# Perceiver kernel: retimed projection and tail steps, filler matmuls that keep TensorE warm in the closing tail, and a down projection accumulated gate by gate

A Trainium2 kernel in raw Bass, reviewed for correctness before it was run.

## The reference

~~~python
import numpy as np
import jax
import jax.numpy as jnp
def _softmax(x, axis=-1):
    return jax.nn.softmax(x, axis=axis)
def _gelu(x):
    return jax.nn.gelu(x, approximate=True)
def _silu(x):
    return jax.nn.silu(x)
def _sigmoid(x):
    return jax.nn.sigmoid(x)
def _layernorm(x, axis=-1, eps=1e-05):
    m = jnp.mean(x, axis=axis, keepdims=True)
    v = jnp.var(x, axis=axis, keepdims=True)
    return (x - m) / jnp.sqrt(v + eps)
def _scatter_add(tgt, idx, src, axis=0):
    return tgt.at[idx].add(src)
def _segment_sum(src, seg, n):
    return jax.ops.segment_sum(src, seg, n)
kernel_name = 'mk_perceiver_d1_seqx_r4_095fae'
def setup_inputs(seed: int=0):
    np.random.seed(seed)
    _w = jnp.asarray
    def _rec_inputs():
        import jax
        import jax.numpy as jnp
        _rk = jax.random.key(seed)
        x = -0.0002928 + 1 * jax.random.normal(jax.random.fold_in(_rk, 1), (4, 256, 256), jnp.float32)
        _lenS = 256 - jax.random.randint(jax.random.fold_in(_rk, 7), (4,), 0, max(1, 256 // 4) + 1, jnp.int32)
        _lenS2 = 4096 - jax.random.randint(jax.random.fold_in(_rk, 8), (4,), 0, max(1, 4096 // 4) + 1, jnp.int32)
        _ctx_1024P = jax.random.normal(jax.random.fold_in(_rk, 11), (4, 16, 256), jnp.float32)
        _ctx_1024c = jax.random.dirichlet(jax.random.fold_in(_rk, 511), 0.3 * jnp.ones((16,), jnp.float32), (4, 4096))
        _ctx_1024t = jnp.einsum('bsk,bkd->bsd', _ctx_1024c, _ctx_1024P)
        _ctx_1024t = _ctx_1024t * jax.lax.rsqrt(jnp.mean(jnp.square(_ctx_1024t)) + 1e-12) * 0.953939
        ctx_1024 = -1.39393e-06 + 0.999914 * (_ctx_1024t + 0.3 * jax.random.normal(jax.random.fold_in(_rk, 611), (4, 4096, 256), jnp.float32))
        return (x, ctx_1024)
    x, ctx_1024 = _rec_inputs()
    def _L0_xattn_setup():
        import jax, jax.numpy as jnp
        import numpy as np
        D_MODEL = 256
        N_HEADS = 16
        D_HEAD = D_MODEL // N_HEADS
        key = jax.random.key(seed)
        ks = jax.random.split(key, 11)
        B, T = (2, 512)
        s = 1.0 / np.sqrt(D_MODEL)
        return {'query': jax.random.normal(ks[0], (B, T, D_MODEL), dtype=jnp.float32), 'key': jax.random.normal(ks[1], (B, T, D_MODEL), dtype=jnp.float32), 'value': jax.random.normal(ks[2], (B, T, D_MODEL), dtype=jnp.float32), 'Wq': jax.random.normal(ks[3], (D_MODEL, D_MODEL), dtype=jnp.float32) * s, 'bq': jnp.zeros((D_MODEL,), dtype=jnp.float32), 'Wk': jax.random.normal(ks[4], (D_MODEL, D_MODEL), dtype=jnp.float32) * s, 'bk': jnp.zeros((D_MODEL,), dtype=jnp.float32), 'Wv': jax.random.normal(ks[5], (D_MODEL, D_MODEL), dtype=jnp.float32) * s, 'bv': jnp.zeros((D_MODEL,), dtype=jnp.float32), 'Wh': jax.random.normal(ks[6], (D_MODEL, D_MODEL), dtype=jnp.float32) * s, 'bh': jnp.zeros((D_MODEL,), dtype=jnp.float32)}
    _L0_xattn_all = _L0_xattn_setup()
    _L0_xattn_in = {k: v for k, v in _L0_xattn_all.items() if k in ('Wq', 'bq', 'Wk', 'bk', 'Wv', 'bv', 'Wh', 'bh')}
    del _L0_xattn_all
    def _L0_attn_setup():
        import jax, jax.numpy as jnp
        import numpy as np
        EMBED = 256
        HEADS = 16
        HD = EMBED // HEADS
        M = 32
        R = 2
        EPS = 1e-06
        C_CONST = 2.0 + EPS
        CHUNK = 128
        def _features(x, omega, quad_nodes, quad_weights):
            B, H, T, D = x.shape
            xn = x / jnp.maximum(jnp.linalg.norm(x, axis=-1, keepdims=True), 1e-12)
            proj = jnp.einsum('bhtd,rhdm->rbhtm', xn, omega)
            s = quad_nodes[:, None, None, None, None]
            sqrt_2s = jnp.sqrt(2.0 * jnp.maximum(s, 0.0))
            arg = jnp.clip(proj * sqrt_2s - s, -20.0, 20.0)
            feat = jnp.exp(arg) / np.sqrt(M).astype(np.float32)
            feat = feat * jnp.sqrt(jnp.maximum(quad_weights, 0.0))[:, None, None, None, None]
            return jnp.transpose(feat, (1, 2, 3, 0, 4)).reshape(B, H, T, R * M)
        key = jax.random.key(seed)
        ks = jax.random.split(key, 4)
        B, T = (2, 512)
        x = jax.random.normal(ks[0], (B, T, EMBED), jnp.float32)
        Wqkv = jax.random.normal(ks[1], (EMBED, 3 * EMBED), jnp.float32) * 0.02
        bqkv = jnp.zeros((3 * EMBED,), jnp.float32)
        Wout = jax.random.normal(ks[2], (EMBED, EMBED), jnp.float32) * 0.02
        bout = jnp.zeros((EMBED,), jnp.float32)
        omega = jax.random.normal(ks[3], (R, HEADS, HD, M), jnp.float32)
        nodes, weights = np.polynomial.laguerre.laggauss(R)
        quad_nodes = jnp.asarray(nodes / C_CONST, jnp.float32)
        quad_weights = jnp.asarray(weights * (C_CONST / 4.0), jnp.float32)
        return {'x': x, 'Wqkv': Wqkv, 'bqkv': bqkv, 'Wout': Wout, 'bout': bout, 'omega': omega, 'quad_nodes': quad_nodes, 'quad_weights': quad_weights}
    _L0_attn_all = _L0_attn_setup()
    _L0_attn_in = {k: v for k, v in _L0_attn_all.items() if k in ('Wqkv', 'bqkv', 'Wout', 'bout', 'omega', 'quad_nodes', 'quad_weights')}
    del _L0_attn_all
    def _L0_ffn_setup():
        import jax, jax.numpy as jnp
        import numpy as np
        DIM = 256
        HIDDEN = 768
        SCALE = 1.0 / 127.0
        def _dequant(w_int, dtype):
            return w_int.astype(dtype) * jnp.asarray(SCALE, dtype)
        key = jax.random.key(seed)
        k_x, k_g, k_u, k_d = jax.random.split(key, 4)
        x = jax.random.normal(k_x, (4, 512, DIM), dtype=jnp.float32)
        w_gate = jax.random.randint(k_g, (HIDDEN, DIM), -127, 128, dtype=jnp.int32)
        w_up = jax.random.randint(k_u, (HIDDEN, DIM), -127, 128, dtype=jnp.int32)
        w_down = jax.random.randint(k_d, (DIM, HIDDEN), -127, 128, dtype=jnp.int32)
        return {'x': x, 'w_gate': w_gate, 'w_up': w_up, 'w_down': w_down}
    _L0_ffn_all = _L0_ffn_setup()
    _L0_ffn_in = {k: v for k, v in _L0_ffn_all.items() if k in ('w_gate', 'w_up', 'w_down')}
    del _L0_ffn_all
    return {'x': x, 'ctx_1024': ctx_1024, 'L0_xattn_Wq': _L0_xattn_in['Wq'], 'L0_xattn_bq': _L0_xattn_in['bq'], 'L0_xattn_Wk': _L0_xattn_in['Wk'], 'L0_xattn_bk': _L0_xattn_in['bk'], 'L0_xattn_Wv': _L0_xattn_in['Wv'], 'L0_xattn_bv': _L0_xattn_in['bv'], 'L0_xattn_Wh': _L0_xattn_in['Wh'], 'L0_xattn_bh': _L0_xattn_in['bh'], 'L0_attn_Wqkv': _L0_attn_in['Wqkv'], 'L0_attn_bqkv': _L0_attn_in['bqkv'], 'L0_attn_Wout': _L0_attn_in['Wout'], 'L0_attn_bout': _L0_attn_in['bout'], 'L0_attn_omega': _L0_attn_in['omega'], 'L0_attn_quad_nodes': _L0_attn_in['quad_nodes'], 'L0_attn_quad_weights': _L0_attn_in['quad_weights'], 'L0_ffn_w_gate': _L0_ffn_in['w_gate'], 'L0_ffn_w_up': _L0_ffn_in['w_up'], 'L0_ffn_w_down': _L0_ffn_in['w_down']}
def reference(x, ctx_1024, L0_xattn_Wq, L0_xattn_bq, L0_xattn_Wk, L0_xattn_bk, L0_xattn_Wv, L0_xattn_bv, L0_xattn_Wh, L0_xattn_bh, L0_attn_Wqkv, L0_attn_bqkv, L0_attn_Wout, L0_attn_bout, L0_attn_omega, L0_attn_quad_nodes, L0_attn_quad_weights, L0_ffn_w_gate, L0_ffn_w_up, L0_ffn_w_down):
    import jax
    import jax.numpy as jnp
    def _L0_xattn_ref(query, key, value, Wq, bq, Wk, bk, Wv, bv, Wh, bh):
        import jax, jax.numpy as jnp
        import numpy as np
        D_MODEL = 256
        N_HEADS = 16
        D_HEAD = D_MODEL // N_HEADS
        B, T_src, _ = query.shape
        T_dst = key.shape[1]
        Q = query @ Wq.T + bq
        K = key @ Wk.T + bk
        V = value @ Wv.T + bv
        Q = Q.reshape(B, T_src, N_HEADS, D_HEAD).transpose(0, 2, 1, 3)
        K = K.reshape(B, T_dst, N_HEADS, D_HEAD).transpose(0, 2, 1, 3)
        V = V.reshape(B, T_dst, N_HEADS, D_HEAD).transpose(0, 2, 1, 3)
        dot = jnp.einsum('bhsd,bhtd->bhst', Q, K) / np.sqrt(D_HEAD)
        scores = jax.nn.softmax(dot, axis=-1)
        out = jnp.einsum('bhst,bhtd->bhsd', scores, V)
        out = out.reshape(B, T_src, D_MODEL)
        return out @ Wh.T + bh
    def _L0_attn_ref(x, Wqkv, bqkv, Wout, bout, omega, quad_nodes, quad_weights):
        import jax, jax.numpy as jnp
        import numpy as np
        EMBED = 256
        HEADS = 16
        HD = EMBED // HEADS
        M = 32
        R = 2
        EPS = 1e-06
        C_CONST = 2.0 + EPS
        CHUNK = 128
        def _features(x, omega, quad_nodes, quad_weights):
            B, H, T, D = x.shape
            xn = x / jnp.maximum(jnp.linalg.norm(x, axis=-1, keepdims=True), 1e-12)
            proj = jnp.einsum('bhtd,rhdm->rbhtm', xn, omega)
            s = quad_nodes[:, None, None, None, None]
            sqrt_2s = jnp.sqrt(2.0 * jnp.maximum(s, 0.0))
            arg = jnp.clip(proj * sqrt_2s - s, -20.0, 20.0)
            feat = jnp.exp(arg) / np.sqrt(M).astype(np.float32)
            feat = feat * jnp.sqrt(jnp.maximum(quad_weights, 0.0))[:, None, None, None, None]
            return jnp.transpose(feat, (1, 2, 3, 0, 4)).reshape(B, H, T, R * M)
        B, T, C = x.shape
        qkv = x @ Wqkv + bqkv
        q, k, v = jnp.split(qkv, 3, axis=-1)
        resh = lambda t: t.reshape(B, T, HEADS, HD).transpose(0, 2, 1, 3)
        q, k, v = (resh(q), resh(k), resh(v))
        qf = _features(q, omega, quad_nodes, quad_weights)
        kf = _features(k, omega, quad_nodes, quad_weights)
        Fd = R * M
        nc = T // CHUNK
        to_chunks = lambda t, last: t.reshape(B, HEADS, nc, CHUNK, last).transpose(2, 0, 1, 3, 4)
        qc = to_chunks(qf, Fd)
        kc = to_chunks(kf, Fd)
        vc = to_chunks(v, HD)
        def step(carry, inp):
            kv_state, k_state = carry
            q_ch, k_ch, v_ch = inp
            kv_prod = jnp.einsum('bhtf,bhtd->bhtfd', k_ch, v_ch)
            kv_cur = jnp.cumsum(kv_prod, axis=2) + kv_state[:, :, None]
            k_cur = jnp.cumsum(k_ch, axis=2) + k_state[:, :, None]
            ctx = jnp.einsum('bhtf,bhtfd->bhtd', q_ch, kv_cur)
            den = jnp.maximum(jnp.einsum('bhtf,bhtf->bht', q_ch, k_cur), 1e-06)
            out_ch = ctx / den[..., None]
            return ((kv_cur[:, :, -1], k_cur[:, :, -1]), out_ch)
        init = (jnp.zeros((B, HEADS, Fd, HD), jnp.float32), jnp.zeros((B, HEADS, Fd), jnp.float32))
        _, outs = jax.lax.scan(step, init, (qc, kc, vc))
        out = outs.transpose(1, 2, 0, 3, 4).reshape(B, HEADS, T, HD)
        out = out.transpose(0, 2, 1, 3).reshape(B, T, C)
        return out @ Wout + bout
    def _L0_ffn_ref(x, w_gate, w_up, w_down):
        import jax, jax.numpy as jnp
        import numpy as np
        DIM = 256
        HIDDEN = 768
        SCALE = 1.0 / 127.0
        def _dequant(w_int, dtype):
            return w_int.astype(dtype) * jnp.asarray(SCALE, dtype)
        wg = _dequant(w_gate, x.dtype)
        wu = _dequant(w_up, x.dtype)
        wd = _dequant(w_down, x.dtype)
        gate = jnp.einsum('bsd,hd->bsh', x, wg)
        up = jnp.einsum('bsd,hd->bsh', x, wu)
        h = jax.nn.silu(gate) * up
        return jnp.einsum('bsh,dh->bsd', h, wd)
    x = x + _L0_xattn_ref(_layernorm(x, axis=-1), ctx_1024, ctx_1024, L0_xattn_Wq, L0_xattn_bq, L0_xattn_Wk, L0_xattn_bk, L0_xattn_Wv, L0_xattn_bv, L0_xattn_Wh, L0_xattn_bh)
    x = x + _L0_attn_ref(_layernorm(x, axis=-1), L0_attn_Wqkv, L0_attn_bqkv, L0_attn_Wout, L0_attn_bout, L0_attn_omega, L0_attn_quad_nodes, L0_attn_quad_weights)
    x = x + _L0_ffn_ref(_layernorm(x, axis=-1), L0_ffn_w_gate, L0_ffn_w_up, L0_ffn_w_down)
    return x
_drawn_inputs = setup_inputs
def setup_inputs(seed=0):
    import zlib
    import numpy as np
    out = dict(_drawn_inputs(seed))
    spreads = {'L0_xattn_bq': (0.0, 0.284),
     'L0_xattn_bk': (0.0, 0.8),
     'L0_xattn_bv': (0.0, 0.1),
     'L0_xattn_bh': (0.0, 0.1),
     'L0_attn_bqkv': (0.0, 0.1),
     'L0_attn_bout': (0.0, 0.1)}
    factors = {'L0_attn_omega': 8.0, 'L0_attn_quad_nodes': 4.231, 'L0_attn_quad_weights': 5.546}
    for name, (base, spread) in spreads.items():
        noise = np.random.default_rng([zlib.crc32(name.encode()), seed]).standard_normal(out[name].shape)
        drawn = base * np.exp(spread * noise) if base else spread * noise
        out[name] = jnp.asarray(drawn.astype(out[name].dtype))
    for name, factor in factors.items():
        out[name] = (out[name] * factor).astype(out[name].dtype)
    return out
~~~

## The kernel before

This version passed the check below.

Parts that the change does not touch are left out, as marked.

~~~python
import concourse.bass as bass
from concourse import mybir
from contextlib import ExitStack
FP32 = mybir.dt.float32
FP32R = mybir.dt.float32r
BF16 = mybir.dt.bfloat16
INT32 = mybir.dt.int32
ALU = mybir.AluOpType
ACT = mybir.ActivationFunctionType
AX = mybir.AxisListType
B, S, D = 4, 256, 256
T = 4096
H = 16
DH = D // H
P = 128
CI = D // P
ST = S // P
CH = 512
NCH = T // CH
TT = CH // P
GH = 4
G = H // GH
STEPS = TT * G
M, R = 32, 2
F = R * M
HID = 768
HB = HID // P
EPS = 1e-5
QUANT = 1.0 / 127.0
KEY_PART = (0, 0, 0, 1, 1, 2)
QUERY_PART = (0, 1, 2, 0, 1, 0)
SLOTS = len(KEY_PART)
STACK = SLOTS * DH
LAG = 2
NPROB = 4
BANKS_ALONE = 4
SAMPLE = 64
DEN_LEAST, DEN_MOST = 2.0 ** -40, 2.0 ** 40
UNITS = {0: ("k", 0, 0), 1: ("k", 0, 1), 4: ("k", 1, 0), 5: ("k", 1, 1),
         8: ("v", 0, 0), 10: ("v", 1, 0), 12: ("v", 2, 0), 14: ("v", 3, 0)}
PROLOGUE = ["ln0", ("k", 0, 0), ("k", 0, 1), "ln0T", ("k", 1, 0), ("k", 1, 1), "q", "kbd",
            "max0", ("v", 0, 0), "max1", ("v", 1, 0), "max2", ("v", 2, 0), "max3", ("v", 3, 0), "maxT"]
SPLIT, SPLIT_LAST = 7, 13
VECTOR_ONLY = (*(f"gate{k}" for k in range(HB)), "ln0", "kbd", "qcopy", "qcopy0", "fullmax", "o", "ss0", "ss1", "norm0", "norm1")
HEAD = ["ln0", "ln0T", "q", "kbd", "max0", "max1", "max2", "max3", "maxT", "qcopy"]
HEAD_GENERAL = ["ln0", "ln0T", "q", "qcopy0", "fullmax", "maxT", "qcopy"]
TAIL_STEPS = [("o", 0), ("oT0", 1), ("oT1", 1), ("yT", 11), ("wh", 1), ("ln1T", 4), ("qk0", 1), ("ss0", 0),
              ("qk1", 1), ("ss1", 0), ("v", 1), ("norm0", 3), ("norm1", 4), ("qkT0", 0), ("qkT1", 1), ("feat0", 1), ("feat1", 1)]
for _g in range(G):
    TAIL_STEPS += [(f"feat{2 * _g + 1}", 1)] if _g else []
    TAIL_STEPS += [(f"A{4 * _g}", 1 if _g else 2), (f"A{4 * _g + 1}", 1)]
    TAIL_STEPS += [(f"feat{2 * _g + 2}", 1)] if _g < G - 1 else []
    TAIL_STEPS += [(f"A{4 * _g + 2}", 1), (f"A{4 * _g + 3}", 1), (f"pv{_g}", 1)]
TAIL_STEPS += [("o2T0", 1), ("o2T1", 1), ("y2T", 1), ("wout", 1), ("ln2T", 4)]
for _k in range(HB):
    TAIL_STEPS += [(f"gu{_k}", 2), (f"gate{_k}", 1)]
TAIL_STEPS += [("down", 2)]
TAIL = [name for name, _ in TAIL_STEPS]
KEYS_STEPS = (2, 6, 7)
def spread(stages):
    at, step = {}, 0
    for name, behind in stages:
        step += behind
        while step % STEPS in KEYS_STEPS and behind:
            step += 1
        at[name] = step
    return at
AT = spread(TAIL_STEPS)
NORMALISED = TAIL.index("oT1") + 1
FEATS = [f"feat{p}" for p in range(H // 2)]
GATES = [f"gu{k}" for k in range(HB)]
HEAD_AT = {"ln0": 110, "ln0T": 113, "q": 115, "kbd": 119, "max0": 120, "max1": 121, "max2": 122, "max3": 123,
           "maxT": 124}
HEAD_AT_FIRST = {**HEAD_AT, "ln0": 112, "ln0T": 114, "q": 116}
ACT_BEHIND = {**{n: 2 for n in FEATS}, **{n: 1 for n in GATES}}
NEEDS = {"maxT": "max3", "oT0": "o", "oT1": "o", "qk1": "ln1T", "v": "ln1T", "qkT0": "norm0", "qkT1": "norm1",
         **{n: "qkT1" for n in FEATS}, **{f"A{h}": "qkT1" for h in range(H)},
         **{f"pv{g}": f"A{GH * g + GH - 1}" for g in range(G)}, "o2T0": "pv3", "o2T1": "pv3",
         **{f"gu{k}": f"gate{k - 2}" if k >= 2 else "ln2T" for k in range(HB)},
         **{f"max{n}": "kbd" for n in range(4)}}
class Signals(dict):
    NAMES = ("ctx_in", "ctx_split",
             "k_proj", "v_proj",
             "k_out", "k_parts", "v_ready",
             "k_written",
             "scores", "exp_done", "pv_done",
             "mscores", "mreduced",
             "x_in", "q_written", "q_stacked", "q_ready", "o_written", "o_in", "stored",
             "product", "operand",
             "variance", "powered",
             "acted", "kfeat",
             "landed")
    def __init__(self, sem, prefix, head):
        for name in self.NAMES:
            self[name] = sem(prefix + name)
        self["k_stacked"] = [sem(prefix + "k_stacked0"), sem(prefix + "k_stacked1")]
        self.stages = {
            "product": ([n for n in head if n not in VECTOR_ONLY], [n for n in TAIL if n not in VECTOR_ONLY]),
            "operand": (head, TAIL),
            "powered": (["ln0"], ["wh", "norm0", "norm1", "wout"]),
            "acted": ([], FEATS + GATES), "kfeat": ([], FEATS),
            "x_in": (["x"], ["x"]),
        }
    def at(self, kind, clock, name):
        heads, tails, is_tail = clock
        per_head, per_tail = self.stages[kind]
        total = (per_tail if is_tail else per_head).index(name) + 1
        if per_head:
            total = heads * len(per_head) + total
        if per_tail:
            total = tails * len(per_tail) + total
        return total
    def ready(self, clock, name, banks):
        stages, products = self.stages["operand"][clock[2]], self.stages["product"][clock[2]]
        i, k = stages.index(name), products.index(name)
        need = NEEDS.get(name)
        i = stages.index(need) if need in stages else i - 1
        if k >= banks:
            i = max(i, stages.index(products[k - banks]))
        return self.at("operand", clock, stages[i])
def perceiver(nc, x, ctxT, wqT, bq, wkT, bk, wvT, bv, whT, bh, wqkv, bqkv, wout, bout,
              omega, nodes, weights, wgT, wuT, wdT, out):
    ctx = ExitStack()
    with ctx:
        def sb(name, shape, dt=FP32):
            return ctx.enter_context(nc.sbuf_tensor(name, shape, dt))
        def sem(name):
            return ctx.enter_context(nc.semaphore(name))
        def scratch(name, shape, dt):
            return nc.dram_tensor(name, shape, dt, kind="Internal").ap()
# ... lines 131 to 136 left out
        wqkv_sb = sb("wqkv_sb", [P, CI, 3 * D])
        wg_r, wu_r, wd_sb = sb("wg", [P, CI, HID], FP32R), sb("wu", [P, CI, HID], FP32R), sb("wd_sb", [P, HB, D])
        om_sb = sb("om_sb", [P, H // 2, P])
        bq_sb, bk_sb = sb("bq_sb", [P, CI]), sb("bk_sb", [P, CI])
# ... lines 141 to 146 left out
        head_mask = sb("head_mask", [P, H // 2])
        half_power, root_power = sb("half_power", [P, ST, 2 * H]), sb("root_power", [P, R])
        ident = sb("ident", [P, P])
        causal = sb("causal", [P, 3 * P])
# ... lines 151 to 154 left out
        krest = sb("krest", [P, CH])
        kstack = [sb(f"kstack{i}", [P, H, CH], BF16) for i in range(2)]
        qparts = sb("qparts", [P, 3, CI, S], BF16)
        qnext, qstack = sb("qnext", [P, H, S], BF16), sb("qstack", [P, H, S], BF16)
        values = [sb(f"values{i}", [P, TT, H, 32]) for i in range(2)]
        probs = [sb(f"probs{i}", [P, GH * S]) for i in range(NPROB)]
        ksample = sb("ksample", [P, CI, H // 2, SAMPLE], BF16)
        chunk_max = sb("chunk_max", [P, ST, H, NCH])
        neg_max = sb("neg_max", [P, ST, 2, H])
        shift_hi, shift_parts = sb("shift_hi", [P, S], BF16), sb("shift_parts", [P, S], BF16)
        one_hot = sb("one_hot", [P, H], BF16)
# ... lines 166 to 168 left out
        verdict, verdict_int = sb("verdict", [1, 1]), sb("verdict_int", [1, 1], INT32)
        xs, xn = sb("xs", [P, ST, D]), sb("xn", [P, ST, D])
        xT = sb("xT", [P, CI, S])
        stats, mv = sb("stats", [P, ST, 6]), sb("mv", [P, ST, 2])
        veps, rstd = sb("veps", [P, ST]), sb("rstd", [P, ST])
        rden = sb("rden", [P, H])
        y = sb("y", [P, ST, D])
        qk = sb("qk", [P, ST, 2 * D])
        o_sb = qk[:, :, :].rearrange("p t (g s) -> p (t g) s", s=S)
        v1 = sb("v1", [P, ST, H, 32])
        ss, rnorm = sb("ss", [P, ST, 2 * H]), sb("rnorm", [P, ST, 2 * H])
        qkT = sb("qkT", [P, 4, S])
        feat = sb("feat", [P, 2, 2, S])
        kfeat = sb("kfeat", [P, 2, 2, S])
        amat = sb("amat", [P, GH, 3 * P])
        flat_amat = amat[:, :, :].rearrange("p a b -> p (a b)")
        wg_int = flat_amat.bitcast(INT32).rearrange("p (i n) -> p i n", i=CI)
        wu_int = [t[:, :, :, :].rearrange("p a b c -> p (a b c)")[:, 0:HID].bitcast(INT32) for t in (feat, kfeat)]
        hid = flat_amat.rearrange("p (k s) -> p k s", s=S)
        x_parts = [sb("x_hi", [P, CI, S], FP32R)[:, :, :], sb("x_lo", [P, CI, S], FP32R)[:, :, :]]
        gate_e, up = kfeat[:, 0, :, :], kfeat[:, 1, :, :]
        wstage = feat[:, :, :, :].rearrange("p a b c -> p (a b c)")
        ps_s = [ctx.enter_context(nc.psum_tensor(f"ps_s{i}", [P, 1024], FP32)) for i in range(2)]
        ps_o = ctx.enter_context(nc.psum_tensor("ps_o", [P, 1024], FP32))
        ps_p = ctx.enter_context(nc.psum_tensor("ps_p", [P, 512], FP32))
        ps_a = ctx.enter_context(nc.psum_tensor("ps_a", [P, 512], FP32))
        w_in, b_in, late_in, om_in, i_in, w_ready = (
            sem(n) for n in ("w_in", "b_in", "late_in", "om_in", "i_in", "w_ready"))
        setup_dve, setup_pool, setup_pow = sem("setup_dve"), sem("setup_pool"), sem("setup_pow")
        hot_rows = sem("hot_rows")
        judged = sem("judged")
        fast = Signals(sem, "f_", HEAD)
        general = Signals(sem, "g_", HEAD_GENERAL)
        block = ctx.enter_context(nc.Block())
        BS = NCH * STEPS
        def looped_passes(eng, body, p0=0):
            body(p0, 0, p0 // 2, True, False)
            with eng.Fori(0, NCH // 2 - 1) as c:
                body(c * 2 + (p0 + 1), 1, c + p0 // 2, False, False)
                body(c * 2 + (p0 + 2), 0, c + (p0 // 2 + 1), False, False)
            body(p0 + NCH - 1, 1, p0 // 2 + NCH // 2 - 1, False, True)
        def unrolled_passes(body):
            for p in range(NCH):
                body(p, p % 2, p // 2, p == 0, p == NCH - 1)
        def stages_at(step, table, behind=None):
            return [n for n in table if table[n] + (behind or {}).get(n, 0) == step]
        def bank_of(c, name, clock, alone):
            if not alone:
                return ps_a
            k = c.stages["product"][clock[2]].index(name) % BANKS_ALONE
            return ps_s[k // 2][:, k % 2 * 512:(k % 2 + 1) * 512]
        def head_of(b):
            return (b, b - 1, False)
        def tail_of(b):
            return (b + 2, b, True)
        def head_general(b):
            return (b, b, False)
        def tail_general(b):
            return (b + 1, b, True)
        def wr(a):
            return a.rearrange("(i p) n -> p i n", p=P)
        @block.sync
        def _(sp):
            def reg(value):
                return value if isinstance(value, int) else sp.to_reg(value)
            def address(value):
                return value if isinstance(value, int) else sp.snap(value)
            def wait_all(*pairs):
                pairs = [(s, reg(v)) for s, v in pairs]
                for s, v in pairs:
                    sp.wait_ge(s, v)
            def load_ctx(c, ppb, q):
                b, t0 = address((q // ppb) % B), address((q % NCH) * CH)
                if not (isinstance(q, int) and q == 0):
                    wait_all((c["ctx_split"], q))
                src = ctxT.rearrange("b (i p) t -> p b i t", p=P)
                sp.dma_start(ctx_raw[:, :, :],
                             src[:, bass.ds(b, 1), :, bass.ds(t0, CH)].rearrange("p b i t -> p (b i) t")
                             ).then_inc(c["ctx_in"], 16)
            def write_keys(c, q):
                for j in range(CI):
                    wait_all((c["k_parts"], q * 2 + (j + 1)))
                    sp.dma_start(kscr[:, j * P:(j + 1) * P, :].rearrange("i p t -> p i t"),
                                 kparts[:, :, j, :]).then_inc(c["k_written"], 16)
            def stack_keys(c, q, par, used=None):
                wait_all((c["k_written"], q * 32 + 32), *([used] if used else []))
                for n in range(SLOTS):
                    sp.dma_start(kstack[par][n * DH:(n + 1) * DH, :, :],
                                 kscr[KEY_PART[n]].rearrange("(h d) t -> d h t", d=DH)
                                 ).then_inc(c["k_stacked"][par], 16)
            def load_x(c, b, *waits):
                b = address(b)
                wait_all(*waits)
                sp.dma_start(xs[:, :, :],
                             x[bass.ds(b, 1), :, :].rearrange("b (i p) d -> p (b i) d", p=P)).then_inc(c["x_in"], 16)
            def stack_queries(c, clock, heads):
                written = reg(heads * 48 + 48)
                wait_all((c["operand"], c.at("operand", clock, "q")))
                for i in range(3):
                    sp.dma_start(qscr[i].rearrange("(j p) s -> p j s", p=P), qparts[:, i, :, :]
# ... lines 269 to 273 left out
            def write_output(c, clock):
                wait_all((c["operand"], c.at("operand", clock, "oT1")))
                for t in range(ST):
                    sp.dma_start(oscr[:, t * P:(t + 1) * P, :].rearrange("h s d -> s h d"),
                                 y[:, t, :].rearrange("p (h d) -> p h d", h=H)).then_inc(c["o_written"], 16)
            def regroup_output(c, tails):
                wait_all((c["o_written"], tails * 32 + 32))
                sp.dma_start(y[:, :, :], oscr.rearrange("(t a) (u s) d -> (a u) t (s d)", t=ST, u=S // DH)
                             ).then_inc(c["o_in"], 16)
            def store(c, clock, b):
                b = address(b)
                wait_all((c["operand"], c.at("operand", clock, "down")))
                sp.dma_start(out[bass.ds(b, 1), :, :].rearrange("b (i p) d -> p (b i) d", p=P),
                             y[:, :, :]).then_inc(c["stored"], 16)
# ... lines 288 to 300 left out
            def fast_pass(b, tail):
                def body(p, par, half, first, last):
                    q = b * NCH + p
                    steps = b * BS + p * STEPS
                    load_ctx(fast, NCH, q + 2)
                    if not tail and last:
                        load_x(fast, 1, (fast["operand"], fast.at("operand", (0, 0, False), "ln0")))
                    if first and tail:
                        load_x(fast, b - 1, (fast["operand"], fast.at("operand", head_of(b), "ln0")))
                    if tail and first:
                        write_output(fast, tail_of(b - 1))
                    write_keys(fast, q + 1)
# ... lines 313 to 371 left out
        def _(pe):
            mm = nc.tensor.matmul
            def project(c, unit, q, par):
                kind, j, part = unit
                hi, lo = ctx_hi[par], ctx_lo[par]
                if kind == "k":
# ... lines 378 to 381 left out
                    if part == CI - 1:
                        last.then_inc(c["k_proj"], 1)
                else:
                    for k in range(CI):
                        for n, (a, w) in enumerate(((hi, wv[0]), (lo, wv[0]), (hi, wv[1]))):
                            last = mm(ps_p[:, 0:D], a[:, k, j * P:(j + 1) * P], w[:, k, :],
                                      start=(k == 0 and n == 0), stop=(k == CI - 1 and n == 2))
                    last.then_inc(c["v_proj"], 1)
            def project_free(c, unit, q, vt):
                kind, j, part = unit
                if kind == "k" and part == 0:
                    pe.wait_ge(c["k_out"], q * 2 + (j + 1))
                    if j == 0:
# ... lines 395 to 400 left out
            def transpose_blocks(bank, src):
                for i in range(CI):
                    for s in range(ST):
                        last = nc.tensor.transpose(bank[:, i * S + s * P:i * S + (s + 1) * P],
                                                   src[:, s, i * P:(i + 1) * P], ident[:, :])
                return last
            def rows(bank, w, n, col=0):
                for t in range(ST):
                    for k in range(CI):
                        last = mm(bank[:, t * n:(t + 1) * n], xT[:, k, t * P:(t + 1) * P], w[:, k, col:col + n],
                                  start=k == 0, stop=k == CI - 1)
                return last
            def stage(c, name, clock, alone):
                pe.wait_ge(c["operand"], c.ready(clock, name, BANKS_ALONE if alone else 1))
                bank = bank_of(c, name, clock, alone)
                kind, n = name.rstrip("0123456789"), name[len(name.rstrip("0123456789")):]
                n = int(n) if n else 0
                if name in ("ln0T", "ln1T", "ln2T"):
                    last = transpose_blocks(bank, xn)
                elif name == "q":
                    for j in range(CI):
                        for k in range(CI):
                            last = mm(bank[:, j * S:(j + 1) * S], wq_sb[:, k, j * P:(j + 1) * P], xT[:, k, :],
                                      start=k == 0, stop=k == CI - 1)
                elif kind == "max":
                    j, t = n // ST, n % ST
                    last = mm(bank[:, :], qparts[:, 0, j, t * P:(t + 1) * P],
                              ksample[:, j, :, :].rearrange("p h k -> p (h k)"), start=True, stop=True)
                elif name == "maxT":
                    for t in range(ST):
                        last = mm(bank[STACK:P, t * P:(t + 1) * P], neg_max[:, t, :, :].rearrange("p a h -> p (a h)"),
                                  ident[:, :], start=True, stop=True, skip_group_check=True)
                elif kind in ("oT", "o2T"):
                    for g in range(G):
                        last = nc.tensor.transpose(bank[:, g * P:(g + 1) * P], o_sb[:, g, n * P:(n + 1) * P],
                                                   ident[:, :])
                elif name == "yT":
                    pe.wait_ge(c["o_in"], clock[1] * 16 + 16)
                    last = transpose_blocks(bank, y)
                elif name == "y2T":
                    last = transpose_blocks(bank, y)
                elif name == "wh":
                    last = rows(bank, wh_sb, D)
                elif name == "wout":
                    last = rows(bank, wout_sb, D)
                elif kind == "qk":
                    for k in range(CI):
                        last = mm(bank[:, :], xT[:, k, n * P:(n + 1) * P], wqkv_sb[:, k, 0:2 * D],
                                  start=k == 0, stop=k == CI - 1)
                elif name == "v":
                    last = rows(bank, wqkv_sb, D, 2 * D)
                elif kind == "qkT":
                    for i in range(4):
                        last = nc.tensor.transpose(bank[:, i * P:(i + 1) * P], qk[:, n, i * P:(i + 1) * P],
                                                   ident[:, :])
                elif kind == "feat":
                    for i in range(2):
                        last = mm(bank[:, i * S:(i + 1) * S], om_sb[:, n, :], qkT[:, 2 * i + n // 4, :],
                                  start=True, stop=True)
                elif kind == "A":
                    p = n // 2
                    pe.wait_ge(c["kfeat"], c.at("kfeat", clock, f"feat{p}"))
                    mm(bank[:, 0:S], kfeat[:, p % 2, n % 2, 0:P], feat[:, p % 2, 0, :], start=True, stop=True)
                    last = mm(bank[:, S:S + P], kfeat[:, p % 2, n % 2, P:S], feat[:, p % 2, 0, P:S],
                              start=True, stop=True)
                elif kind == "pv":
                    for j in range(GH):
                        mm(bank[32 * j:32 * j + 32, 0:S], v1[:, 0, n * GH + j, :], amat[:, j, 0:S],
                           start=True, stop=False, skip_group_check=True)
                        last = mm(bank[32 * j:32 * j + 32, P:S], v1[:, 1, n * GH + j, :], amat[:, j, S:S + P],
                                  start=False, stop=True, skip_group_check=True)
                elif kind == "gu":
                    for i, w in enumerate((wg_r, wu_r)):
                        for k in range(CI):
                            for part in range(2):
                                last = mm(bank[:, i * S:(i + 1) * S], w[:, k, n * P:(n + 1) * P],
                                          x_parts[part][:, k, :], start=k + part == 0, stop=k + part == CI)
                elif name == "down":
                    for t in range(ST):
                        for k in range(HB):
                            last = mm(bank[:, t * D:(t + 1) * D], hid[:, k, t * P:(t + 1) * P], wd_sb[:, k, :],
                                      start=k == 0, stop=k == HB - 1)
                last.then_inc(c["product"], 1)
            def products(c, names, clock, alone=False):
                for name in names:
                    if name not in VECTOR_ONLY:
                        stage(c, name, clock, alone)
            def value_product(c, n, s, par, starts, stops, vtile):
                i, g = s // G, s % G
                pe.wait_ge(c["exp_done"], n + 3)
                if g == 0:
                    pe.wait_ge(c["v_ready"], vtile + 2)
                for j in range(GH):
                    last = mm(ps_o[32 * j:32 * j + 32, g * S:(g + 1) * S],
                              values[par][:, i, g * GH + j, :], probs[s % NPROB][:, j * S:(j + 1) * S],
                              start=bool(starts and i == 0 and g % 2 == 0),
                              stop=bool(stops and i == TT - 1), skip_group_check=True)
                last.then_inc(c["pv_done"], 1)
            def attend_pass(c, batch, q, n0, vt, stacked, par, first, last_chunk, next_values, at_step, out_free=None):
                pe.wait_ge(c["k_stacked"][par], stacked * 96 + 96)
                for s in range(STEPS):
                    i, g = s // G, s % G
                    pe.wait_ge(c["exp_done"], n0 + (s + 1))
                    if first and s < G:
                        pe.wait_ge(c["q_ready"], batch * G + (s + 1))
                    for j in range(GH):
                        last = mm(ps_s[s % 2][:, j * S:(j + 1) * S],
                                  kstack[par][:, g * GH + j, i * P:(i + 1) * P],
                                  qstack[:, g * GH + j, :], start=True, stop=True)
                    last.then_inc(c["scores"], 1)
                    if s >= LAG:
                        if s == LAG and first and out_free is not None:
                            pe.wait_ge(c["operand"], out_free)
                        value_product(c, n0 + (s - LAG), s - LAG, par, first, last_chunk, vt + (s - LAG) // G)
                    elif not first:
                        value_product(c, n0 + (s - LAG), STEPS + s - LAG, 1 - par, False, False, vt + (-1))
                    if s in UNITS and (UNITS[s][0] == "k" or next_values):
                        project_free(c, UNITS[s], q + 1, vt + TT)
                        project(c, UNITS[s], q + 1, 1 - par)
                    at_step(s)
                if last_chunk:
                    for s in range(STEPS - LAG, STEPS):
                        value_product(c, n0 + s, s, par, False, True, vt + s // G)
            pe.sem_inc(fast["pv_done"], NPROB)
            pe.wait_ge(setup_dve, 2)
            pe.wait_ge(setup_pool, 4)
            pe.wait_ge(b_in, 16 * 4)
            for item in PROLOGUE:
                if item in HEAD:
                    products(fast, [item], (0, 0, False))
                else:
                    project_free(fast, item, 0, 0)
                    project(fast, item, 0, 0)
            pe.wait_ge(hot_rows, 2)
            def fast_pass(b, tail):
                def body(p, par, half, first, last_chunk):
                    def at_step(s):
                        if not isinstance(p, int):
                            return
                        step = p * STEPS + s
                        if tail:
                            products(fast, stages_at(step, AT), tail_of(b - 1))
                        products(fast, stages_at(step, HEAD_AT if tail else HEAD_AT_FIRST), (b + 1, b, False))
                    attend_pass(fast, b, b * NCH + p, b * BS + p * STEPS, b * (NCH * TT) + p * TT,
                                b * (NCH // 2) + half, par, first, last_chunk, True, at_step,
                                fast.at("operand", tail_of(b - 1), "o") if tail else None)
                return body
            looped_passes(pe, fast_pass(0, False))
            pe.wait_ge(late_in, 16 * 15)
            pe.wait_ge(w_ready, 1)
            with pe.Fori(1, B) as b:
                unrolled_passes(fast_pass(b, True))
            products(fast, TAIL[:NORMALISED], tail_of(B - 1), True)
            pe.wait_ge(judged, 1)
            nc.tensor.transpose(ps_a[0:1, 0:P], den_ok[:, 0:1], ident[:, :]).then_inc(judged, 1)
            products(fast, TAIL[NORMALISED:], tail_of(B - 1), True)
            pe.wait_ge(judged, 3)
            with pe.If(pe.value_load(verdict_int[0:1, 0:1]) < 1):
# ... lines 559 to 565 left out
                with pe.Fori(0, B) as b:
                    products(c, ["ln0T", "q"], head_general(b))
                    def maximum_pass(p, par, half, first, last_chunk):
                        pe.wait_ge(c["k_stacked"][par], (b * NCH + half) * 96 + 96)
                        if first:
                            pe.wait_ge(c["operand"], c.at("operand", head_general(b), "qcopy0"))
                        q, n0 = b * (2 * NCH) + p, b * BS + p * STEPS
                        for s in range(STEPS):
                            t, hp = s // (H // 2), s % (H // 2)
                            pe.wait_ge(c["mreduced"], n0 + (s + 1))
                            for j in range(2):
                                h = 2 * hp + j
                                last = mm(ps_s[s % 2][:, j * CH:(j + 1) * CH],
                                          qstack[0:STACK, h, t * P:(t + 1) * P], kstack[par][0:STACK, h, :],
                                          start=True, stop=True)
                            last.then_inc(c["mscores"], 1)
                            if s in UNITS and (UNITS[s][0] == "k" or last_chunk):
                                project_free(c, UNITS[s], q + 1, b * (NCH * TT))
                                project(c, UNITS[s], q + 1, 1 - par)
# ... lines 585 to 593 left out
        def _(pool):
# ... lines 595 to 622 left out
            def power(c, name, clock):
                pool.wait_ge(c["variance"], c.at("powered", clock, name))
                if name[:4] == "norm":
                    n = int(name[4:])
# ... lines 627 to 646 left out
            for k in range(CI):
                pool.dma_start(wu_int[k], wuT[k * P:(k + 1) * P, :]).then_inc(i_in, 16)
            pool.dma_start(wd_sb[:, :, :].bitcast(INT32), wr(wdT)).then_inc(i_in, 16)
            def tail(c, clock):
                power(c, "wh", clock)
                power(c, "norm0", clock)
                power(c, "norm1", clock)
                for p in range(H // 2):
                    pool.wait_ge(c["acted"], c.at("acted", clock, f"feat{p}"))
                    for k in range(2):
                        last = pool.tensor_tensor(kfeat[:, p % 2, k, :], feat[:, p % 2, 1, :],
# ... lines 658 to 674 left out
        def _(act):
            def probabilities(c, n, s):
                act.wait_ge(c["scores"], n + 1)
                act.wait_ge(c["pv_done"], n + 1)
                nc.scalar.activation(probs[s % NPROB][:, :], ps_s[s % 2][:, :], ACT.Exp,
                                     scale=float(DH) ** -0.5).then_inc(c["exp_done"], 1)
            def stage(c, name, clock, alone=False):
                if name in FEATS:
                    p = FEATS.index(name)
                    act.wait_ge(c["operand"], c.at("operand", clock, name))
                    nc.scalar.activation(feat[:, p % 2, :, :], feat[:, p % 2, :, :], ACT.Exp, bias=node_neg[:, :]
                                         ).then_inc(c["acted"], 1)
                else:
                    k = GATES.index(name)
                    act.wait_ge(c["product"], c.at("product", clock, name))
                    bank = bank_of(c, name, clock, alone)
                    nc.scalar.activation(gate_e[:, k % 2, :], bank[:, 0:S], ACT.Exp, scale=-QUANT)
# ... lines 692 to 719 left out
        def _(dve):
# ... lines 721 to 749 left out
            def layernorm(c, name, clock):
# ... lines 751 to 755 left out
                dve.drain()
                v.tensor_scalar(veps[:, :], mv[:, :, 1], EPS, None, ALU.add).then_inc(c["variance"], 1)
                dve.wait_ge(c["powered"], c.at("powered", clock, name))
                for t in range(ST):
                    last = v.tensor_scalar(xn[:, t, :], xs[:, t, :], mv[:, t, 0:1], rstd[:, t:t + 1],
# ... lines 761 to 768 left out
            def normalise(bank, t, floor):
# ... lines 770 to 784 left out
                return v.tensor_tensor(y[:, t, :].rearrange("p (h d) -> p h d", d=DH), heads[:, :, 0:DH],
                                       rden[:, :].unsqueeze(2).to_broadcast([P, H, DH]), ALU.mult)
            def stage(c, name, clock, alone=False, used=None):
                heads, tails, is_tail = clock
                kind, n = name.rstrip("0123456789"), name[len(name.rstrip("0123456789")):]
# ... lines 790 to 792 left out
                if name not in VECTOR_ONLY:
                    bank = bank_of(c, name, clock, alone)
                    dve.wait_ge(c["product"], c.at("product", clock, name))
                if name == "ln0":
                    dve.wait_ge(c["x_in"], c.at("x_in", clock, "x") * 16)
                    last = layernorm(c, name, clock)
                elif name == "ln2T":
# ... lines 800 to 857 left out
                elif name in ("wh", "wout"):
                    if name == "wh":
                        dve.wait_ge(c["x_in"], c.at("x_in", clock, "x") * 16)
                    residual(bank, bh_sb if name == "wh" else bout_sb)
                    last = layernorm(c, name, clock)
# ... lines 863 to 868 left out
                elif kind == "ss":
# ... lines 870 to 873 left out
                    dve.drain()
                    v.tensor_scalar(ss[:, n, :], ss[:, n, :], 1e-24, None, ALU.max).then_inc(c["variance"], 1)
                    dve.sem_inc(c["operand"], 1)
                    return
                elif kind == "norm":
                    dve.wait_ge(c["powered"], c.at("powered", clock, name))
                    qk3 = qk[:, n, :].rearrange("p (h d) -> p h d", d=DH)
                    last = v.tensor_tensor(qk3, qk3, rnorm[:, n, :].unsqueeze(2).to_broadcast([P, 2 * H, DH]), ALU.mult)
                elif kind == "qkT":
                    last = v.tensor_copy(qkT[:, :, n * P:(n + 1) * P], bank[:, :].rearrange("p (i s) -> p i s", i=4))
                elif kind == "feat":
                    v.tensor_scalar(feat[:, n % 2, :, :].rearrange("p a s -> p (a s)"), bank[:, :],
                                    clip_most[:, :], clip_least[:, :], ALU.min, ALU.max).then_inc(c["operand"], 1)
                    return
                elif kind == "A":
# ... lines 889 to 891 left out
                elif kind == "gu":
                    dve.wait_ge(c["acted"], c.at("acted", clock, name))
                    last = v.tensor_tensor(hid[:, n, :], up[:, n % 2, :], bank[:, 0:S], ALU.mult)
                elif kind == "gate":
# ... lines 896 to 901 left out
                elif name == "down":
                    last = v.scalar_tensor_tensor(y[:, :, :], bank[:, :].rearrange("p (t d) -> p t d", t=ST),
                                                  QUANT ** 3, xs[:, :, :], ALU.mult, ALU.add)
                last.then_inc(c["operand"], 1)
            for i in range(2):
                v.memset(values[i][:, :, :, DH:32], 0.0)
# ... lines 908 to 1037 left out
def kernel(**inputs):
# ... lines 1039 to 1054 left out
    aps = [nc.dram_tensor(k, a.shape, mybir.dt.from_np(a.dtype), kind="ExternalInput").ap()
           for k, a in arrays.items()]
    out = nc.dram_tensor("out", (B, S, D), FP32, kind="ExternalOutput").ap()
# ... lines 1058 to 1061 left out
~~~

## The change

The change shortens the exposed tail of the last batch. While nothing else occupies TensorE, `keep_warm` issues filler matmuls into the projection bank `ps_p` so that the array clock stays up across the waits. The down projection is accumulated in `ps_a`, one hidden block at a time, as soon as each `gate{k}` is ready, instead of all at the end. A few stages and the last value projection are also moved by a step or more to balance the steady loop.

~~~diff
--- before.py
+++ after.py
@@ -36,28 +36,30 @@
 BANKS_ALONE = 4
 SAMPLE = 64
 DEN_LEAST, DEN_MOST = 2.0 ** -40, 2.0 ** 40
 UNITS = {0: ("k", 0, 0), 1: ("k", 0, 1), 4: ("k", 1, 0), 5: ("k", 1, 1),
-         8: ("v", 0, 0), 10: ("v", 1, 0), 12: ("v", 2, 0), 14: ("v", 3, 0)}
+         8: ("v", 0, 0), 10: ("v", 1, 0), 12: ("v", 2, 0), 13: ("v", 3, 0)}
 PROLOGUE = ["ln0", ("k", 0, 0), ("k", 0, 1), "ln0T", ("k", 1, 0), ("k", 1, 1), "q", "kbd",
             "max0", ("v", 0, 0), "max1", ("v", 1, 0), "max2", ("v", 2, 0), "max3", ("v", 3, 0), "maxT"]
 SPLIT, SPLIT_LAST = 7, 13
 VECTOR_ONLY = (*(f"gate{k}" for k in range(HB)), "ln0", "kbd", "qcopy", "qcopy0", "fullmax", "o", "ss0", "ss1", "norm0", "norm1")
 HEAD = ["ln0", "ln0T", "q", "kbd", "max0", "max1", "max2", "max3", "maxT", "qcopy"]
 HEAD_GENERAL = ["ln0", "ln0T", "q", "qcopy0", "fullmax", "maxT", "qcopy"]
 TAIL_STEPS = [("o", 0), ("oT0", 1), ("oT1", 1), ("yT", 11), ("wh", 1), ("ln1T", 4), ("qk0", 1), ("ss0", 0),
-              ("qk1", 1), ("ss1", 0), ("v", 1), ("norm0", 3), ("norm1", 4), ("qkT0", 0), ("qkT1", 1), ("feat0", 1), ("feat1", 1)]
+              ("qk1", 1), ("ss1", 0), ("v", 1), ("norm0", 3), ("norm1", 4), ("qkT0", 1), ("qkT1", 1), ("feat0", 1), ("feat1", 1)]
 for _g in range(G):
     TAIL_STEPS += [(f"feat{2 * _g + 1}", 1)] if _g else []
-    TAIL_STEPS += [(f"A{4 * _g}", 1 if _g else 2), (f"A{4 * _g + 1}", 1)]
+    TAIL_STEPS += [(f"A{4 * _g}", 2 if _g < 2 else 1), (f"A{4 * _g + 1}", 1)]
     TAIL_STEPS += [(f"feat{2 * _g + 2}", 1)] if _g < G - 1 else []
     TAIL_STEPS += [(f"A{4 * _g + 2}", 1), (f"A{4 * _g + 3}", 1), (f"pv{_g}", 1)]
 TAIL_STEPS += [("o2T0", 1), ("o2T1", 1), ("y2T", 1), ("wout", 1), ("ln2T", 4)]
 for _k in range(HB):
     TAIL_STEPS += [(f"gu{_k}", 2), (f"gate{_k}", 1)]
-TAIL_STEPS += [("down", 2)]
+TAIL_STEPS += [("down", 4)]
 TAIL = [name for name, _ in TAIL_STEPS]
 KEYS_STEPS = (2, 6, 7)
+WARM = {"yT": 30, "ln1T": 18, "v": 4, "norm0": 18, "norm1": 16, "ln2T": 18, "y2T": 6, "o2T0": 4,
+        **{f"A{h}": 3 for h in range(0, H, 2)}, **{f"gu{k}": 4 for k in range(1, HB)}, "down": 4}
 def spread(stages):
     at, step = {}, 0
     for name, behind in stages:
         step += behind
@@ -212,9 +214,9 @@
                 body(p, p % 2, p // 2, p == 0, p == NCH - 1)
         def stages_at(step, table, behind=None):
             return [n for n in table if table[n] + (behind or {}).get(n, 0) == step]
         def bank_of(c, name, clock, alone):
-            if not alone:
+            if not alone or name == "down":
                 return ps_a
             k = c.stages["product"][clock[2]].index(name) % BANKS_ALONE
             return ps_s[k // 2][:, k % 2 * 512:(k % 2 + 1) * 512]
         def head_of(b):
@@ -475,15 +477,27 @@
                             for part in range(2):
                                 last = mm(bank[:, i * S:(i + 1) * S], w[:, k, n * P:(n + 1) * P],
                                           x_parts[part][:, k, :], start=k + part == 0, stop=k + part == CI)
                 elif name == "down":
-                    for t in range(ST):
-                        for k in range(HB):
-                            last = mm(bank[:, t * D:(t + 1) * D], hid[:, k, t * P:(t + 1) * P], wd_sb[:, k, :],
-                                      start=k == 0, stop=k == HB - 1)
+                    for k in range(HB - 1 if alone else 0, HB):
+                        last = down_part(c, k, bank)
                 last.then_inc(c["product"], 1)
+            def down_part(c, k, bank, clock=None):
+                if clock is not None:
+                    pe.wait_ge(c["operand"], c.at("operand", clock, f"gate{k}"))
+                for t in range(ST):
+                    last = mm(bank[:, t * D:(t + 1) * D], hid[:, k, t * P:(t + 1) * P], wd_sb[:, k, :],
+                              start=k + t == 0, stop=k == HB - 1, skip_group_check=True)
+                return last
+            def keep_warm(n):
+                for _ in range(n):
+                    mm(ps_p[:, :], kstack[0][:, 0, 0:P], kstack[0][:, 0, :], start=True, stop=True)
             def products(c, names, clock, alone=False):
                 for name in names:
+                    if alone:
+                        keep_warm(WARM.get(name, 0))
+                    if alone and name[:4] == "gate" and name != f"gate{HB - 1}":
+                        down_part(c, int(name[4:]), ps_a, clock)
                     if name not in VECTOR_ONLY:
                         stage(c, name, clock, alone)
             def value_product(c, n, s, par, starts, stops, vtile):
                 i, g = s // G, s % G
~~~

## The check

The check is the build for the chip, then a run in the instruction-level simulator with its race detector on. The run must end, and the outputs must be finite and agree with the reference within bounds. The ways it can end:

A. it passes
B. a data race: two accesses to the same memory (SBUF, PSUM or DRAM) that nothing orders, a PSUM bank conflict among them
C. a semaphore race: a wait that different increments can meet, or an increment or clear that is not ordered with a wait and can change what the wait sees
D. deadlock or hang: instructions wait on each other for ever, whether the build finds the cycle, the simulator stops, or the run times out
E. NaN or inf turns up in an output or on the way
F. wrong values: finite, but they differ from the reference by more than the check allows
G. a read of memory that was never written or still holds another tile's data, or an access out of bounds
H. the build refuses the kernel: no space, an operand or instruction that the hardware rules do not allow, or a check of the builder such as low-precision accumulation
I. the chip stops the program with an error

## The review, before the run

**Step table.** Recomputing `spread` with the new offsets gives qkT0 32, feat0 35, A0 40, A4 48, A8 58, pv3 72, ln2T 80, gu5 101, gate5 104 and down 108. The order of `TAIL` is unchanged, so every `Signals.at` count still holds. `down` at 108 stays ahead of the next head's `ln0` at 110, which the head clock `(b + 1, b, False)` needs.

ACT runs feat two steps behind. The tightest feat-to-A distances are feat5 57 to A10 61 and feat7 64 to A14 68, so PE never waits for an exp that sits behind scores it has not issued. Safe.

**Unit v3 at step 13.** It now directly follows v2 at step 12, and both write `ps_p[:, 0:D]`, so `project_free` must wait for v2's evacuation. A hang needs the evacuating engine to put a step-13 stage (pv0 at 45, A10 at 61) ahead of that evacuation. That code is not shown; this is a small risk.

**Down accumulation.** `start=k + t == 0` sets the flag once. The Trainium skill's page "PSUM — Partial Sum Buffer" says this clears the written-bits of the whole bank over the written quadrants. The first t=1 matmul therefore overwrites, and later ones add. `value_product` already relies on this with `g % 2 == 0`.

With `alone`, parts 0 to 4 run at gate0 to gate4 and `stage` runs k=5: six parts and one `product` increment. `down_part` waits for `gate{k}`, so `hid[:, k]` is final, and DVE's gu{k+1} writes another slice. DVE finishes gate{k} without needing gu{k+1}, so there is no cycle.

DVE picks the bank through the same `bank_of`, so both sides use `ps_a`. Its earlier occupant is the verdict transpose. That is safe if DVE reads it before gate0, which is likely in the gap before yT but is not shown.

**Filler output.** `keep_warm` writes all of `ps_p`. Its last real reader is the evacuation of the over-run v3 unit for chunk 32. PE has no direct wait on that `v_ready`. If DVE evacuates, program order up to `o` and `judged` covers it. If ACT does, the last `exp_done` wait covers it when the evacuation precedes the last exp.

**Filler input.** This place deserves the least trust: `mm(ps_p[:, :], kstack[0][:, 0, 0:P], kstack[0][:, 0, :], ...)`. All 128 rows have been written, and bf16 with 512 columns fits a bank. The question is ordering.

SP's pass body calls `write_keys(fast, q + 1)` with no condition, and `b` is a runtime loop value, so the last iteration cannot leave it out. At b=3, p=7 the current chunk is q=31 with par 1. PE projects chunk 32, and `stack_keys` should then send six DMAs into `kstack[1 - par]`, which is `kstack[0]`.

On PE, only the start of a following pass waits on their semaphore: `pe.wait_ge(c["k_stacked"][par], stacked * 96 + 96)`. No fast pass follows. PE's last such wait on parity 0 was for chunk 30.

Before the 30 fillers ahead of yT, PE waits only on `operand` for o and on `judged` ≥ 1. These come from DVE, and no visible DVE wait takes in `k_stacked`. The `o_in` wait sits inside `stage`, after those fillers.

The skill page "DMA: Bandwidth & Descriptors" says only the full completion count shows that data has landed, and that sharing a queue is not a substitute for the completion wait. In time the stacking probably ends before the fillers, and their result is discarded, so values would survive. A detector that follows semaphores would still see a DMA write and a PE read that nothing orders. `kstack[1]` would have avoided this: PE waited for its chunk 31, and no later stack into it is issued.

A hidden SP wait could close the hole only if it reached PE through DVE before `judged`, which seems unlikely.

**Numerics.** The down sum per output element keeps its order over k. No new NaN source is visible.

Chances: A 0.37, B 0.47, C 0.02, D 0.06, E 0.01, F 0.03, G 0.01, H 0.02, I 0.01.
Forecast: B

## The result

The version failed with a data race.

~~~text
RaceCondition: Single-core race (core 0)
READ(kstack0) without proper synchronization with prior op WRITE(kstack0) that updates f_k_stacked0 to 1552, but this READ only waited on f_k_stacked0 >= 1536. The prior op is SDMA packets on HWDGE queue of SP (qSPDynamicHW) engines 0,1,2,3,4,5,6,7,8,9,10,11,12,13,14,15 (#354 on engine 0).
Prior Instruction I-557 :  SP DMACopy wait:S[f_exp_done]>=R[SP_tmp_553] out=[dt.bfloat16@kstack0_set:[[8192, 16], [512, 16], [1, 512]]] in=[dt.bfloat16@kscr_set:[[512, 16], [8192, 16], [1, 512]]] queue=qSPDynamicHW mode=Copy oob_is_err=True cce_op=AluOpType.bypass single_packet=False ant_dge_precooked=True  update:S[f_k_stacked0]+=16
Current Instruction I-4822 :  PE Matmult out=[dt.float32@ps_p_set:[[512, 128], [1, 512]]] in=[dt.bfloat16@kstack0_set:[[8192, 128], [1, 512]], dt.bfloat16@kstack0_set:[[8192, 128], [1, 128]]] start_tensor_calc=True stop_tensor_calc=True tile_size=(128, 128) tile_position=(0, 0) 
~~~

## The repair

A later version passed the same check. Against the failing version:

~~~diff
--- before.py
+++ after.py
@@ -484,19 +484,19 @@
             def down_part(c, k, bank, clock=None):
                 if clock is not None:
                     pe.wait_ge(c["operand"], c.at("operand", clock, f"gate{k}"))
                 for t in range(ST):
                     last = mm(bank[:, t * D:(t + 1) * D], hid[:, k, t * P:(t + 1) * P], wd_sb[:, k, :],
                               start=k + t == 0, stop=k == HB - 1, skip_group_check=True)
                 return last
             def keep_warm(n):
                 for _ in range(n):
-                    mm(ps_p[:, :], kstack[0][:, 0, 0:P], kstack[0][:, 0, :], start=True, stop=True)
+                    mm(ps_p[:, :], qstack[:, 0, 0:P], qstack[:, 0:2, :].rearrange("p h s -> p (h s)"), start=True, stop=True)
             def products(c, names, clock, alone=False):
                 for name in names:
                     if alone:
                         keep_warm(WARM.get(name, 0))
                     if alone and name[:4] == "gate" and name != f"gate{HB - 1}":
                         down_part(c, int(name[4:]), ps_a, clock)
                     if name not in VECTOR_ONLY:
                         stage(c, name, clock, alone)
             def value_product(c, n, s, par, starts, stops, vtile):
~~~

## Why

**The fault.** `keep_warm` reads `kstack[0]` in the closing tail:

`mm(ps_p[:, :], kstack[0][:, 0, 0:P], kstack[0][:, 0, :], start=True, stop=True)`

The tool's current instruction matches this line. It is a PE matmul that takes both operands from `kstack0` (128 and 512 columns) and writes 512 columns of `ps_p`. The fault is that SP is still allowed to write that buffer at this point.

**The arithmetic.** `stack_keys` issues one DMA per slot. With `SLOTS` = 6 and 16 per completion, one stack adds 96 to `k_stacked[par]`. Chunks alternate parity, so the 32 real chunks put 16 stacks into `kstack[0]`, the even chunks from 0 to 30. That gives 16 × 96 = 1536.

PE's last wait on this semaphore is at the top of the pass with b = 3, p = 6, half = 3, where `stacked` is 3 · 4 + 3 = 15. `pe.wait_ge(c["k_stacked"][par], stacked * 96 + 96)` then asks for 1536. The next pass, p = 7, waits on the other parity.

The unconditional projection and `write_keys(fast, q + 1)` also prepare a chunk 32, which no pass consumes. Its stack is the seventeenth into `kstack[0]`. The first of its six DMAs raises the count to 1552, the number the tool prints against "only waited on f_k_stacked0 >= 1536".

**Order of events.** In PE's code the b = 3, p = 6 wait comes first, then the p = 7 pass, then `TAIL[:NORMALISED]`, which has no filler entry in `WARM`. Then come the `judged` wait and the 30 fillers ahead of yT. The DMA itself waits on `f_exp_done`, which presumably orders it after earlier PE reads of the buffer; the value waited for is in a register and is not printed. Nothing carries its completion back to PE before the flagged read. Before the change this over-run stack did no harm, because PE did not read `kstack[0]` again in the fast path.

**The repair.** The only changed line points both filler operands at `qstack`: `qstack[:, 0, 0:P]`, and `qstack[:, 0:2, :]` flattened to 2 × 256 = 512 columns. It is still bf16, 128 rows and one bank of output.

PE already reads `qstack` in the last batch behind `pe.wait_ge(c["q_ready"], batch * G + (s + 1))`, up to 16. This removes the conflicting access rather than hiding it. The over-run stack still happens, but no filler reads its target.

The retimed `TAIL_STEPS`, the `UNITS` move, the part-by-part `down` in `ps_a` and the filler writes to `ps_p` are the same in the version that passed. They have nothing to do with this failure.

**Not settled.** The lines that fill `qstack`, including any over-run copy for a fifth batch, are left out. That they are ordered with the fillers rests on the passing run. The message does not say which group of fillers the flagged matmul belongs to, nor whether the DMA was still moving when PE read. Using `kstack[1]` would also fit the count, since its sixteenth stack, chunk 31, is its last on the fast path and PE waits for 1536 there; not run.

## On a chip

Probably no wrong output. The code shown uses the filler products nowhere, and each is written with `start=True`, so a mixture of old and new key bytes would be discarded. This rests on the code; no run on a chip is shown, and the skill's DMA page says that bytes read before the full completion count may be stale.

## The review in hindsight

The review forecast the right letter and named the cause. The deciding step was to ask who else touches the fillers' input. It followed `write_keys(fast, q + 1)` to the chunk 32 that nobody consumes, put its stack in `kstack[1 - par]` = `kstack[0]`, and found that PE's last wait on parity 0 was for chunk 30. The tool's 1536 and 1552 are exactly that gap. It also separated unharmed values from an unordered access, and so did not slide to A or F.

Two small points remain. "In time the stacking probably ends before the fillers" has no timing behind it, though the argument did not need it. The review also stopped short of the numbers: 15 · 96 + 96 = 1536 against a seventeenth stack starting at 1552 could have been written down from the printed lines, given the call of `stack_keys` for chunk 32 that the review inferred. The numbers would not have settled its remaining doubt, which lay in the lines left out.

Its other doubts, such as the v3 unit at step 13, the `ps_a` occupant and the filler writes to `ps_p`, were kept low. The repaired version, which leaves all of them as they are, passed.

## What to carry to other kernels

An instruction whose result is thrown away still reads its operands, and those reads need an order like any others. When dummy work is added after a pipelined loop, count the producer's stages that run past the last consumer and see which of the alternating buffers they land in. Compare the last value the reading engine waited for with the last value the writer will reach; if the writer goes higher, look for something else that orders the two. If nothing does, wait for the writer's full completion count or choose another operand, and check that operand's earlier and later writers in the same way.
